# A change to a kernel

A Trainium2 kernel in raw Bass. Each change is traced through the code before it is run; then its result is given, and at the end why.

## The inputs

From the reference program:

~~~python
kernel_name = 'mk_seq_postln_d1_jaxref_r8_398a40'
~~~

The reference program's inputs, by name, type and shape:

~~~text
L0_attn_x: float32 [2, 1024, 128]
L0_attn_wq: float32 [128, 128]
L0_attn_wk: float32 [128, 128]
L0_attn_wv: float32 [128, 128]
L0_attn_wgq: float32 [128, 64]
L0_attn_wgk: float32 [128, 64]
L0_attn_wgv: float32 [128, 64]
L0_attn_r_out_w: float32 [64, 128]
L0_attn_gate_local_w: float32 [16, 8]
L0_attn_gate_remote_w: float32 [16, 8]
L0_attn_w_out: float32 [128, 128]
L0_ffn_w1_w: float32 [512, 128]
L0_ffn_w1_s: float32 [512]
L0_ffn_w2_w: float32 [512, 128]
L0_ffn_w2_s: float32 [512]
L0_ffn_h1_w: float32 [512, 512]
L0_ffn_h1_s: float32 [512]
L0_ffn_h2_w: float32 [512, 512]
L0_ffn_h2_s: float32 [512]
L0_ffn_w3_w: float32 [128, 512]
L0_ffn_w3_s: float32 [128]
~~~

## The kernel

This version passes the check below.

~~~python
from contextlib import ExitStack
import numpy as np
import concourse.bass as bass
from concourse import mybir
F32 = mybir.dt.float32
BF16 = mybir.dt.bfloat16
F32R = mybir.dt.float32r
I32 = mybir.dt.int32
ALU = mybir.AluOpType
ACT = mybir.ActivationFunctionType
AX = mybir.AxisListType
P = 128
D = 128
W = 32
NA, NC = 4, 4
LC = 2
HD = 8
NL = 64
B, S = 2, 1024
CHUNK = S // NL
TOK = B * S
TILES = TOK // P
BPT = P // W
GT = 4
GROUPS = TILES // GT
GN = GT * P
TPB = S // P
GPB = TPB // GT
GL = GN // CHUNK
HID = 512
M = HID // P
FT = 2
FN = FT * P
FB = TILES // FT
RING = 3
NEG = -1.0e30
FFN_W = (2 * HID, M * HID, M * HID, M * D)
EPS = 1e-5
QK_SCALE = 1.0 / float(np.sqrt(HD))
C_ID, C_WIN, C_WIN0 = 0, 128, 192
C_LAT = 256
LATW = NL + 2 * (S // W - 1)
C_PATT = C_LAT + LATW
C_ONE = C_PATT + 128
C_CM = C_ONE + 32
C_LM = C_CM + NC
C_END = C_LM + LC
def latents(t):
    return GL * ((t // GT) % GPB + 1)
def constants():
    p = np.arange(P)
    a, q = p // 32, p % 32
    c = np.zeros((P, C_END), np.float32)
    c[:, C_ID:C_ID + 128] = np.eye(P)
    j = np.arange(2 * W)
    inside = (j[None] > q[:, None]) & (j[None] <= q[:, None] + W)
    c[:, C_WIN:C_WIN + 64] = np.where(inside, 0.0, NEG)
    c[:, C_WIN0:C_WIN0 + 64] = np.where(inside & (j[None] >= W), 0.0, NEG)
    u = np.arange(LATW) - 2 * (S // W - 1)
    c[:, C_LAT:C_LAT + LATW] = np.where(u[None] <= (q[:, None] // CHUNK), 0.0, NEG)
    cols = np.arange(P)
    same = (a[:, None] == (cols[None] // HD) % NA) & ((q // HD)[:, None] == cols[None] // 32)
    c[:, C_PATT:C_PATT + 128] = same
    c[:, C_ONE:C_ONE + 32] = a[:, None] == (np.arange(32)[None] // HD)
    c[:, C_CM:C_CM + NC] = (q // HD)[:, None] == np.arange(NC)[None]
    c[:, C_LM:C_LM + LC] = (q // HD)[:, None] == np.arange(LC)[None]
    return c
def ring_plan():
    order = []
    for kind, *at in parts_of_work():
        if kind == "proj":
            g, part = at
            order += [(n, g) for n in PROJ[part]]
        elif kind == "flag":
            order.append(("flag", 0))
        elif kind == "ffn":
            order.append(ffn_use(*at))
    return {use: n for n, use in enumerate(order)}
PROJ = (("q", "k"), ("gq", "v"), ("gkv", "zl", "zr"))
FFN_PARTS = (M, 2, 2, 2)
def ffn_use(f, stage, j):
    if stage == 3:
        return ("z", f) if j == 0 else ("zt", f)
    return (("ab", "h1", "h2")[stage], f, j)
def parts_of_work():
    out = [("proj", 0, 0), ("proj", 0, 1), ("proj", 0, 2), ("split", 0), ("scores", 0), ("lscores", 0), ("shift", 0),
           ("split", 1)]
    for t in range(TILES + 2):
        def tile(kind, at):
            return [(kind, at)] if 0 <= at < TILES else []
        def project(part):
            return [("proj", t // GT + 1, part)] if t % GT == GT - 2 and t // GT + 1 < GROUPS else []
        f = t // 2 - 1
        half = t % 2
        def ffn(when, stage, *parts):
            return [("ffn", f, stage, j) for j in parts] if f >= 0 and half == when else []
        out += tile("scores", t + 1) + tile("y_norm", t - 1) + tile("lshift", t)
        out += ffn(1, 2, 0)
        out += project(0) + tile("x1_rows", t - 1) + tile("x1_turn", t - 1)
        out += tile("turn", t) + tile("x1_lo", t - 1) + tile("lturn", t)
        out += tile("lscores", t + 1) + project(1)
        out += ffn(0, 0, 0, 1, 2, 3) + ffn(1, 2, 1)
        out += tile("shift", t + 1) + tile("pv", t) + project(2) + tile("weigh", t)
        out += ffn(0, 1, 0) + ffn(1, 3, 0)
        out += tile("rem", t)
        out += ffn(0, 1, 1)
        out += tile("y", t)
        out += ffn(1, 3, 1)
        if t == 0:
            out += [("check", 0), ("split", 2), ("check", 1), ("split", 3)]
        if t == 1:
            out += [("check", 2), ("check", 3), ("flag",)]
    return out
def seq_block(nc, x_rows, x_cols, proj_w, gates_w, r_out_w, out_w, ffn_w0, ffn_w1, ffn_w2, ffn_w3, scales, consts, out):
    ffn_w = (ffn_w0, ffn_w1, ffn_w2, ffn_w3)
    plan = ring_plan()
    use_at = {n: use for use, n in plan.items()}
    work = parts_of_work()
    with ExitStack() as ctx:
        def sb(name, shape, dt=F32):
            return ctx.enter_context(nc.sbuf_tensor(name, shape, dt))
        def ps(name, shape):
            return ctx.enter_context(nc.psum_tensor(name, shape, F32))
        sems = {}
        def sem(name):
            if name not in sems:
                sems[name] = ctx.enter_context(nc.semaphore(name))
            return sems[name]
        scores_ps = ps("scores_ps", [P, 2, 512])
        lscores_ps = ps("lscores_ps", [P, BPT, LC, NL])
        pv_ps = ps("pv_ps", [P, 4, 128])
        mix_ps = ps("mix_ps", [P, 512])
        ring = [ps(f"ring{i}", [P, 512]) for i in range(RING)]
        cst = sb("cst", [P, C_END])
        xT = [sb(f"xT{i}", [P, GN]) for i in range(2)]
        xr = [sb(f"xr{i}", [P, GT, D]) for i in range(2)]
        wp = sb("wp", [P, 6, 128])
        gw = sb("gw", [P, 2])
        row = sb("row", [LC * 32, 128])
        wo = sb("wo", [P, 128])
        wraw = [sb(f"wraw{i}", [P, max(FFN_W)]) for i in range(2)]
        w_hi = [sb(f"w_hi{i}", [P, n], F32R) for i, n in enumerate(FFN_W)]
        w_lo = [sb(f"w_lo{i}", [P, n], F32R) for i, n in enumerate(FFN_W)]
        w_max = sb("w_max", [P, len(FFN_W) + 1])
        flag_max = sb("flag_max", [1, 1])
        flag = sb("flag", [1, 1], I32)
        sc = sb("sc", [P, 4 * M + 1])
        idb = sb("idb", [P, 128], BF16)
        maskb = sb("maskb", [P, 128 + LATW], BF16)
        gpat = sb("gpat", [P, 2, 128])
        negh = sb("negh", [P, FT])
        qa = sb("qa", [P, NA, GN])
        gqa = sb("gqa", [P, NA, GN])
        kc = sb("kc", [P, NC, W + GN])
        vx = [sb(f"vx{i}", [P, GN // W, NC, NA, HD]) for i in range(2)]
        gate = [sb(f"gate{i}", [P, 2, GN]) for i in range(2)]
        qt = sb("qt", [P, GN])
        xpool = sb("xpool", [P, GL])
        gvt = sb("gvt", [P, GL])
        gvr = sb("gvr", [P, 32])
        gkc = [sb(f"gkc{i}", [P, LC, NL]) for i in range(2)]
        gvx = [sb(f"gvx{i}", [P, NL // 32, LC, NA, HD]) for i in range(2)]
        mx = sb("mx", [P, BPT * NC])
        lmx = sb("lmx", [P, BPT * LC])
        pr = [sb(f"pr{i}", [P, BPT, NC, 2 * W]) for i in range(2)]
        lpr = [sb(f"lpr{i}", [P, BPT, LC, NL]) for i in range(2)]
        prT = sb("prT", [P, NC, BPT, 2 * W])
        lprT = sb("lprT", [P, LC, 2, BPT, 32])
        rden = sb("rden", [P, 128])
        rlden = sb("rlden", [64, 128])
        loc = sb("loc", [P, 128])
        remp = sb("remp", [64, 128])
        rmt = sb("rmt", [P, 128])
        comb = sb("comb", [P, 128])
        res = sb("res", [P, GT, D])
        st = sb("st", [P, GT, 6])
        mv = sb("mv", [P, GT, 2])
        ve = sb("ve", [P, GT])
        rs = sb("rs", [P, GT])
        x1 = [sb(f"x1_{i}", [P, GT, D]) for i in range(2)]
        x1_hi = sb("x1_hi", [P, GN], F32R)
        x1_lo = sb("x1_lo", [P, GN], F32R)
        silu = [sb(f"silu{i}", [P, FN]) for i in range(2)]
        hf = [sb(f"hf{i}", [P, 2, FN]) for i in range(2)]
        h_hi = [sb(f"h_hi{i}", [P, M, FN], F32R) for i in range(2)]
        h_lo = [sb(f"h_lo{i}", [P, M, FN], F32R) for i in range(2)]
        zs = sb("zs", [P, FN])
        res2 = sb("res2", [P, FT, D])
        st2 = sb("st2", [P, FT, 6])
        mv2 = sb("mv2", [P, FT, 2])
        ve2 = sb("ve2", [P, FT])
        rs2 = sb("rs2", [P, FT])
        fin = [sb(f"fin{i}", [P, FT, D]) for i in range(2)]
        ident = cst[:, C_ID:C_ID + 128]
        ones_a = cst[:, C_ONE:C_ONE + 32]
        s_h = [sc[:, (2 + i) * M:(3 + i) * M] for i in range(2)]
        s_dn = sc[:, 4 * M:4 * M + 1]
        def bank(use):
            return ring[plan[use] % RING]
        def wait_full(eng, use):
            eng.wait_ge(sem(f"{use[0]}_mm"), number(use) + 1)
        def number(use):
            kind, g, *j = use
            return g * {"ab": M, "h1": 2, "h2": 2}[kind] + j[0] if j else g
        def wait_free(pe, use):
            n = plan[use] - RING
            if n < 0:
                return
            kind, g, *j = use_at[n]
            u = number(use_at[n]) + 1
            readers = {
                "q": (("qa_ready", NA * u), ("qt_ready", u)),
                "gq": (("gqa_ready", NA * u),),
                "k": (("kc_ready", NC * u),),
                "gkv": (("gkc_ready", LC * u), ("gvt_ready", u)),
                "v": (("vx_ready", NA * u),),
                "zl": (("gate_ready", 2 * u - 1),),
                "zr": (("gate_ready", 2 * u),),
                "ab": (("hf_ready", chunk(g, 0, j[0]) + 1),) if j else (),
                "h1": (("hf_ready", chunk(g, 1, 2 * j[0]) + 2),) if j else (),
                "h2": (("hf_ready", chunk(g, 2, 2 * j[0]) + 2),) if j else (),
                "flag": (("flag_max_ready", 1),),
                "z": (("zs_ready", u),),
                "zt": (("res2_ready", u),),
            }[kind]
            for name, value in readers:
                pe.wait_ge(sem(name), value)
        def chunk(f, stage, m):
            return (3 * f + stage) * M + m
        block = ctx.enter_context(nc.Block())
        @block.sync
        def _(sp):
            def load_x_cols(g):
                if g >= 2:
                    sp.wait_ge(sem("v_mm"), g - 1)
                    sp.wait_ge(sem("xpool_ready"), g - 1)
                sp.dma_start(xT[g % 2][:, :], x_cols[:, g * GN:(g + 1) * GN]).then_inc(sem(f"xT_in{g % 2}"), 16)
            def load_x_rows(g):
                if g >= 2:
                    sp.wait_ge(sem("res_ready"), GT * (g - 1))
                sp.dma_start(xr[g % 2][:, :, :], x_rows.rearrange("(t p) d -> p t d", p=P)[:, g * GT:(g + 1) * GT, :]).then_inc(
                    sem(f"xr_in{g % 2}"), 16)
            def load_ffn(i):
                if i >= 2:
                    sp.wait_ge(sem("w_lo_ready"), i - 1)
                sp.dma_start(wraw[i % 2][:, 0:FFN_W[i]], ffn_w[i]).then_inc(sem(f"wraw_in{i % 2}"), 16)
            def store(f):
                sp.wait_ge(sem("fin_ready"), FT * (f + 1))
                sp.dma_start(out.rearrange("(t p) d -> p t d", p=P)[:, f * FT:(f + 1) * FT, :],
                             fin[f % 2][:, :, :]).then_inc(sem(f"out_done{f % 2}"), 16)
            sp.dma_start(wp[:, :, :], proj_w).then_inc(sem("wp_in"), 16)
            load_x_cols(0)
            sp.dma_start(cst[:, :], consts).then_inc(sem("cst_in"), 16)
            sp.dma_start(gw[:, :], gates_w).then_inc(sem("gw_in"), 16)
            sp.dma_start(sc[:, :], scales).then_inc(sem("sc_in"), 16)
            load_ffn(0)
            load_ffn(1)
            load_x_cols(1)
            load_x_rows(0)
            sp.dma_start(row[:, :], r_out_w).then_inc(sem("row_in"), 16)
            sp.dma_start(wo[:, :], out_w).then_inc(sem("wo_in"), 16)
            load_ffn(2)
            load_ffn(3)
            load_x_rows(1)
            for g in range(2, GROUPS):
                load_x_cols(g)
                load_x_rows(g)
                for f in range(2 * g - 4, 2 * g - 2):
                    store(f)
            for f in range(2 * GROUPS - 4, FB):
                store(f)
            for i in range(2):
                sp.wait_ge(sem(f"out_done{i}"), 16 * FB // 2)
        @block.gpsimd
        def _(pool):
            for i in range(2):
                pool.memset(vx[i][:, :, :, :, :], 0.0).then_inc(sem("vx_zero"), 1)
            pool.memset(negh[:, :], -0.5).then_inc(sem("negh_set"), 1)
            def front(g):
                if g >= 1:
                    pool.wait_ge(sem("scores_done"), GT * g)
                if g % GPB:
                    pool.wait_ge(sem("kc_ready"), NC * g)
                    pool.tensor_copy(kc[:, :, 0:W], kc[:, :, GN:GN + W]).then_inc(sem("k_front"), 1)
                else:
                    pool.memset(kc[:, :, 0:W], 0.0).then_inc(sem("k_front"), 1)
            def rstd(i, n, var, power, rec, signal):
                pool.wait_ge(sem(var), i + 1)
                if i == 0:
                    pool.wait_ge(sem("negh_set"), 1)
                pool.tensor_tensor(rec, power, negh[:, 0:n], ALU.pow).then_inc(sem(signal), 1)
            def split_w(i):
                n = FFN_W[i]
                pool.wait_ge(sem("w_hi_ready"), i + 1)
                pool.tensor_tensor(w_lo[i][:, :], wraw[i % 2][:, 0:n], w_hi[i][:, :].bitcast(F32), ALU.subtract).then_inc(
                    sem("w_lo_ready"), 1)
            def split_h(f, stage, j):
                pair = chunk(f, stage, 2 * j) // 2
                o = stage % 2
                pool.wait_ge(sem("hi_ready"), pair + 1)
                pool.tensor_tensor(h_lo[o][:, 2 * j:2 * j + 2, :], hf[pair % 2][:, :, :], h_hi[o][:, 2 * j:2 * j + 2, :].bitcast(F32),
                                   ALU.subtract).then_inc(sem("lo_ready"), 1)
            for kind, *at in work:
                if kind == "proj" and at[1] == 0:
                    front(at[0])
                elif kind == "split":
                    split_w(at[0])
                elif kind == "ffn":
                    f, stage, j = at
                    if stage == 0 and j % 2:
                        split_h(f, stage, j // 2)
                    elif stage in (1, 2):
                        split_h(f, stage, j)
                    elif stage == 3 and j == 1:
                        rstd(f, FT, "var2_ready", ve2[:, :], rs2[:, :], "rstd2_ready")
                elif kind == "y_norm":
                    i = at[0] % GT
                    rstd(at[0], 1, "var_ready", ve[:, i:i + 1], rs[:, i:i + 1], "rstd_ready")
        @block.scalar
        def _(act):
            def proj(g, part):
                if part == 0:
                    wait_full(act, ("q", g))
                    if g == 0:
                        act.wait_ge(sem("q_zero"), 1)
                    else:
                        act.wait_ge(sem("scores_done"), GT * g)
                    for a in range(NA):
                        r = slice(32 * a, 32 * a + 32)
                        act.activation(qa[r, a, :], bank(("q", g))[r, :], ACT.Copy, scale=QK_SCALE).then_inc(sem("qa_ready"), 1)
                    if g >= 1:
                        act.wait_ge(sem("zr_mm"), g)
                    act.activation(qt[:, :], bank(("q", g))[:, :], ACT.Copy).then_inc(sem("qt_ready"), 1)
                elif part == 1:
                    wait_full(act, ("gq", g))
                    if g == 0:
                        act.wait_ge(sem("q_zero"), 2)
                    else:
                        act.wait_ge(sem("lscores_done"), GT * g)
                    for a in range(NA):
                        r = slice(32 * a, 32 * a + 32)
                        act.activation(gqa[r, a, :], bank(("gq", g))[r, :], ACT.Copy, scale=QK_SCALE).then_inc(sem("gqa_ready"), 1)
                else:
                    if g >= 2:
                        act.wait_ge(sem("comb_ready"), GT * (g - 1))
                    for i, z in enumerate(("zl", "zr")):
                        wait_full(act, (z, g))
                        act.activation(gate[g % 2][:, i, :], bank((z, g))[:, :], ACT.Tanh, scale=0.5).then_inc(sem("gate_ready"), 1)
            def exp(t):
                act.wait_ge(sem("sub_ready"), t + 1)
                v = pr[t % 2][:, :, :, :]
                act.activation(v, v, ACT.Exp).then_inc(sem("exp_ready"), 1)
            def latent_exp(t):
                act.wait_ge(sem("lsub_ready"), t + 1)
                v = lpr[t % 2][:, :, :, 0:latents(t)]
                act.activation(v, v, ACT.Exp).then_inc(sem("lexp_ready"), 1)
            def upper(f, stage, j):
                n = chunk(f, stage, 2 * j)
                act.wait_ge(sem("hf_ready"), n + 2)
                if j == 0 and f >= 1 and stage == 0:
                    act.wait_ge(sem("z_mm"), f)
                elif j == 0 and f >= 1 and stage == 1:
                    act.wait_ge(sem("h2_mm"), 2 * f)
                elif j == 0 and stage == 2:
                    act.wait_ge(sem("h1_mm"), 2 * (f + 1))
                act.activation(h_hi[stage % 2][:, 2 * j:2 * j + 2, :], hf[n // 2 % 2][:, :, :], ACT.Copy).then_inc(sem("hi_ready"), 1)
            def ffn(f, stage, j):
                if stage == 0:
                    u = f * M + j
                    wait_full(act, ("ab", f, j))
                    if u >= 2:
                        act.wait_ge(sem("hf_ready"), chunk((u - 2) // M, 0, (u - 2) % M) + 1)
                    act.activation(silu[u % 2][:, :], bank(("ab", f, j))[:, 0:FN], ACT.Silu,
                                   scale=sc[:, j:j + 1]).then_inc(sem("silu_ready"), 1)
                    if j == 2:
                        upper(f, stage, 0)
                elif stage in (1, 2):
                    n = chunk(f, stage, 2 * j)
                    wait_full(act, (f"h{stage}", f, j))
                    act.wait_ge(sem("lo_ready"), n // 2 - 1)
                    for i in range(2):
                        m = 2 * j + i
                        act.activation(hf[n // 2 % 2][:, i, :], bank((f"h{stage}", f, j))[:, i * FN:(i + 1) * FN], ACT.Gelu,
                                       scale=s_h[stage - 1][:, m:m + 1]).then_inc(sem("hf_ready"), 1)
                    upper(f, stage, j)
                elif j == 0:
                    wait_full(act, ("z", f))
                    if f >= 1:
                        act.wait_ge(sem("zt_mm"), f)
                    act.activation(zs[:, :], bank(("z", f))[:, 0:FN], ACT.Copy, scale=s_dn).then_inc(sem("zs_ready"), 1)
            def x1_hi_cols(t):
                f, i = t // FT, t % GT
                act.wait_ge(sem("x1t_mm"), t + 1)
                if t % FT == 0 and f >= 2:
                    act.wait_ge(sem("ab_mm"), M * (f - 1))
                act.activation(x1_hi[:, i * P:(i + 1) * P], mix_ps[:, 0:P], ACT.Copy).then_inc(sem("x1_hi_ready"), 1)
            def split_w(i):
                n = FFN_W[i]
                act.wait_ge(sem(f"wraw_in{i % 2}"), 16 * (i // 2 + 1))
                act.activation(w_hi[i][:, :], wraw[i % 2][:, 0:n], ACT.Copy).then_inc(sem("w_hi_ready"), 1)
            act.wait_ge(sem("sc_in"), 16)
            for kind, *at in work:
                if kind == "proj":
                    proj(*at)
                elif kind == "lshift":
                    exp(*at)
                    latent_exp(*at)
                elif kind == "ffn":
                    ffn(*at)
                    if at[1:] == [0, M - 1]:
                        upper(at[0], 0, 1)
                elif kind == "x1_turn":
                    x1_hi_cols(*at)
                elif kind == "split":
                    split_w(*at)
        @block.vector
        def _(dve):
            def constants_on_chip():
                dve.memset(qa[:, :, :], 0.0).then_inc(sem("q_zero"), 1)
                dve.memset(gqa[:, :, :], 0.0).then_inc(sem("q_zero"), 1)
                for i in range(2):
                    dve.memset(gvx[i][:, :, :, :, :], 0.0).then_inc(sem("l_zero"), 1)
                dve.wait_ge(sem("cst_in"), 16)
                dve.tensor_copy(idb[:, :], ident).then_inc(sem("masks_ready"), 1)
                dve.tensor_copy(maskb[:, :], cst[:, C_WIN:C_LAT + LATW]).then_inc(sem("masks_ready"), 1)
                dve.wait_ge(sem("gw_in"), 16)
                for i in range(2):
                    dve.tensor_scalar(gpat[:, i, :], cst[:, C_PATT:C_PATT + 128], gw[:, i:i + 1], None,
                                      ALU.mult).then_inc(sem("gpat_ready"), 1)
            def pool_x(g):
                dve.wait_ge(sem(f"xT_in{g % 2}"), 16 * (g // 2 + 1))
                if g >= 1:
                    dve.wait_ge(sem("gkv_mm"), g)
                dve.tensor_reduce(xpool[:, :], xT[g % 2][:, :].rearrange("p (n c) -> p n c", c=CHUNK),
                                  AX.X, ALU.add).then_inc(sem("xpool_ready"), 1)
            def proj(g, part):
                if part == 0:
                    wait_full(dve, ("k", g))
                    dve.wait_ge(sem("k_front"), g + 1)
                    for c in range(NC):
                        dve.tensor_scalar(kc[:, c, W:W + GN], bank(("k", g))[:, :], cst[:, C_CM + c:C_CM + c + 1], None,
                                          ALU.mult).then_inc(sem("kc_ready"), 1)
                    if g == 0:
                        pool_x(0)
                elif part == 1:
                    wait_full(dve, ("v", g))
                    if g == 0:
                        dve.wait_ge(sem("vx_zero"), 2)
                    elif g >= 2:
                        dve.wait_ge(sem("pv_done"), GT * (g - 1) + 1)
                    for a in range(NA):
                        r = slice(32 * a, 32 * a + 32)
                        dve.transpose(vx[g % 2][r, :, :, a, :],
                                      bank(("v", g))[r, :].rearrange("p (b c d) -> p b c d", c=NC, d=HD)).then_inc(sem("vx_ready"), 1)
                else:
                    latents_of(g)
            def latents_of(g):
                b, n0 = g // GPB, (g % GPB) * GL
                wait_full(dve, ("gkv", g))
                if g == 0:
                    dve.wait_ge(sem("l_zero"), 2)
                for c in range(LC):
                    dve.tensor_scalar(gkc[b % 2][:, c, n0:n0 + GL], bank(("gkv", g))[:, 0:GL],
                                      cst[:, C_LM + c:C_LM + c + 1], 1.0 / CHUNK, ALU.mult, ALU.mult).then_inc(sem("gkc_ready"), 1)
                if g >= 1:
                    dve.wait_ge(sem("gvr_ready"), g)
                dve.tensor_scalar(gvt[:, :], bank(("gkv", g))[:, GL:2 * GL], 1.0 / CHUNK, None, ALU.mult).then_inc(sem("gvt_ready"), 1)
                dve.wait_ge(sem("gvt_ready"), g + 1)
                if g >= 1:
                    dve.wait_ge(sem("gvx_ready"), NA * g)
                dve.transpose(gvr[:, :], gvt[:, :]).then_inc(sem("gvr_ready"), 1)
                dve.wait_ge(sem("gvr_ready"), g + 1)
                for a in range(NA):
                    r = slice(32 * a, 32 * a + 32)
                    dve.tensor_copy(gvx[b % 2][r, n0 // 32, :, a, :],
                                    gvr[r, 0:LC * HD].rearrange("p (c d) -> p c d", c=LC)).then_inc(sem("gvx_ready"), 1)
                if g + 1 < GROUPS:
                    pool_x(g + 1)
            def shift(t):
                s = scores_ps[:, :, :].rearrange("p k (r j) -> p (k r) j", j=2 * W)
                dve.wait_ge(sem("scores_done"), t + 1)
                if t >= 1:
                    dve.wait_ge(sem("sub_ready"), t)
                dve.tensor_reduce(mx[:, :], s, AX.X, ALU.max).then_inc(sem("max_ready"), 1)
                dve.wait_ge(sem("max_ready"), t + 1)
                if t >= 2:
                    dve.wait_ge(sem("prT_ready"), t - 1)
                dve.tensor_tensor(pr[t % 2][:, :, :, :].rearrange("p b c j -> p (b c) j"), s,
                                  mx[:, :].unsqueeze(2).to_broadcast([P, BPT * NC, 2 * W]), ALU.subtract).then_inc(sem("sub_ready"), 1)
            def latent_shift(t):
                n = latents(t)
                s = lscores_ps[:, :, :, 0:n].rearrange("p b c n -> p (b c) n")
                dve.wait_ge(sem("lscores_done"), t + 1)
                if t >= 1:
                    dve.wait_ge(sem("lsub_ready"), t)
                dve.tensor_reduce(lmx[:, :], s, AX.X, ALU.max).then_inc(sem("lmax_ready"), 1)
                dve.wait_ge(sem("lmax_ready"), t + 1)
                if t >= 2:
                    dve.wait_ge(sem("lprT_ready"), t - 1)
                dve.tensor_tensor(lpr[t % 2][:, :, :, 0:n].rearrange("p b c n -> p (b c) n"), s,
                                  lmx[:, :].unsqueeze(2).to_broadcast([P, BPT * LC, n]), ALU.subtract).then_inc(sem("lsub_ready"), 1)
            def turn(t):
                dve.wait_ge(sem("exp_ready"), t + 1)
                if t >= 1:
                    dve.wait_ge(sem("pv_done"), t)
                dve.transpose(prT[:, :, :, :].rearrange("p c b j -> p b c j"), pr[t % 2][:, :, :, :]).then_inc(sem("prT_ready"), 1)
            def latent_turn(t):
                dve.wait_ge(sem("lexp_ready"), t + 1)
                if t >= 1:
                    dve.wait_ge(sem("lpv_done"), t)
                n = latents(t) // 32
                for c in range(LC):
                    dve.transpose(lprT[:, c, 0:n, :, :].rearrange("p n b q -> p b n q"),
                                  lpr[t % 2][:, :, c, 0:32 * n].rearrange("p b (n j) -> p b n j", j=32)).then_inc(sem("lprT_ready"), 1)
            def weigh(t):
                g, i = t // GT, t % GT
                dve.wait_ge(sem("lpv_done"), t + 1)
                if t >= 1:
                    dve.wait_ge(sem("remp_ready"), t)
                dve.reciprocal(rlden[:, :], pv_ps[64:128, 2, :]).then_inc(sem("rlden_ready"), 1)
                if t >= 1:
                    dve.wait_ge(sem("loc_ready"), 2 * t)
                dve.reciprocal(rden[:, :], pv_ps[:, 1, :]).then_inc(sem("rden_ready"), 1)
                dve.wait_ge(sem("rlden_ready"), t + 1)
                if t >= 1:
                    dve.wait_ge(sem("rem_mm"), t)
                dve.tensor_tensor(remp[:, :], pv_ps[0:64, 2, :], rlden[:, :], ALU.mult).then_inc(sem("remp_ready"), 1)
                dve.wait_ge(sem("rden_ready"), t + 1)
                if t >= 1:
                    dve.wait_ge(sem("comb_ready"), t)
                dve.tensor_tensor(loc[:, :], pv_ps[:, 0, :], rden[:, :], ALU.mult).then_inc(sem("loc_ready"), 1)
                dve.wait_ge(sem("loc_ready"), 2 * t + 1)
                dve.wait_ge(sem("gate_ready"), 2 * (g + 1))
                cols = slice(i * P, (i + 1) * P)
                dve.scalar_tensor_tensor(out=loc[:, :], in0=gate[g % 2][:, 0, cols], scalar=1.0, in1=loc[:, :],
                                         op0=ALU.add, op1=ALU.mult).then_inc(sem("loc_ready"), 1)
            def combine(t):
                g, i = t // GT, t % GT
                cols = slice(i * P, (i + 1) * P)
                dve.wait_ge(sem("rem_mm"), t + 1)
                if t >= 1:
                    dve.wait_ge(sem("comb_ready"), t)
                dve.scalar_tensor_tensor(out=rmt[:, :], in0=gate[g % 2][:, 1, cols], scalar=1.0, in1=mix_ps[:, 0:P],
                                         op0=ALU.add, op1=ALU.mult).then_inc(sem("rmt_ready"), 1)
                dve.wait_ge(sem("rmt_ready"), t + 1)
                dve.wait_ge(sem("loc_ready"), 2 * t + 2)
                if t >= 1:
                    dve.wait_ge(sem("y_mm"), t)
                dve.tensor_tensor(comb[:, :], loc[:, :], rmt[:, :], ALU.add).then_inc(sem("comb_ready"), 1)
            def norm(i, r, n, stats, mean_var, power, before, after):
                dve.wait_ge(sem(before), i + 1)
                for k in range(n):
                    dve.bn_stats(stats[:, k, :], r[:, k, :]).then_inc(sem(f"{after}_stats"), 1)
                for k in range(n):
                    dve.wait_ge(sem(f"{after}_stats"), i * n + k + 1)
                    dve.bn_aggr(mean_var[:, k, :], stats[:, k, :]).then_inc(sem(f"{after}_aggr"), 1)
                dve.wait_ge(sem(f"{after}_aggr"), (i + 1) * n)
                dve.tensor_scalar(power, mean_var[:, :, 1], EPS, None, ALU.add).then_inc(
                    sem("var_ready" if after == "x1" else "var2_ready"), 1)
            def first_norm(t):
                g, i = t // GT, t % GT
                dve.wait_ge(sem("y_mm"), t + 1)
                if i == 0:
                    dve.wait_ge(sem(f"xr_in{g % 2}"), 16 * (g // 2 + 1))
                if t >= GT:
                    dve.wait_ge(sem("x1_ready"), t - GT + 1)
                dve.scalar_tensor_tensor(out=res[:, i, :], in0=mix_ps[:, 0:D], scalar=0.5, in1=xr[g % 2][:, i, :],
                                         op0=ALU.mult, op1=ALU.add).then_inc(sem("res_ready"), 1)
                norm(t, res[:, i:i + 1], 1, st[:, i:i + 1], mv[:, i:i + 1], ve[:, i:i + 1], "res_ready", "x1")
            def x1_rows(t):
                f, i = t // FT, t % GT
                if f >= 4 and t % FT == 0:
                    dve.wait_ge(sem("res2_ready"), f - 3)
                dve.wait_ge(sem("rstd_ready"), t + 1)
                dve.tensor_scalar(x1[(t // GT) % 2][:, i, :], res[:, i, :], mv[:, i, 0:1], rs[:, i:i + 1],
                                  ALU.subtract, ALU.mult).then_inc(sem("x1_ready"), 1)
            def ffn(f, stage, j):
                if stage == 0:
                    n = chunk(f, 0, j)
                    wait_full(dve, ("ab", f, j))
                    dve.wait_ge(sem("silu_ready"), f * M + j + 1)
                    if n >= 4:
                        dve.wait_ge(sem("lo_ready"), n // 2 - 1)
                    dve.scalar_tensor_tensor(out=hf[n // 2 % 2][:, n % 2, :], in0=bank(("ab", f, j))[:, FN:2 * FN],
                                             scalar=sc[:, M + j:M + j + 1], in1=silu[j % 2][:, :],
                                             op0=ALU.mult, op1=ALU.mult).then_inc(sem("hf_ready"), 1)
                elif stage == 3 and j == 1:
                    t = FT * f
                    wait_full(dve, ("zt", f))
                    if f >= 1:
                        dve.wait_ge(sem("fin_ready"), FT * f)
                    dve.tensor_tensor(res2[:, :, :], bank(("zt", f))[:, 0:FN].rearrange("p (i d) -> p i d", i=FT),
                                      x1[(t // GT) % 2][:, t % GT:t % GT + FT, :], ALU.add).then_inc(sem("res2_ready"), 1)
                    norm(f, res2, FT, st2, mv2, ve2[:, :], "res2_ready", "x2")
                    dve.wait_ge(sem("rstd2_ready"), f + 1)
                    if f >= 2:
                        dve.wait_ge(sem(f"out_done{f % 2}"), 16 * (f // 2))
                    for i in range(FT):
                        dve.tensor_scalar(fin[f % 2][:, i, :], res2[:, i, :], mv2[:, i, 0:1], rs2[:, i:i + 1],
                                          ALU.subtract, ALU.mult).then_inc(sem("fin_ready"), 1)
            def x1_lo_cols(t):
                i = t % GT
                dve.wait_ge(sem("x1_hi_ready"), t + 1)
                cols = slice(i * P, (i + 1) * P)
                dve.tensor_tensor(x1_lo[:, cols], mix_ps[:, 0:P], x1_hi[:, cols].bitcast(F32), ALU.subtract).then_inc(
                    sem("x1_lo_ready"), 1)
            def check_w(i):
                dve.wait_ge(sem("w_lo_ready"), i + 1)
                dve.tensor_reduce(w_max[:, i:i + 1], w_lo[i][:, :].bitcast(F32), AX.X, ALU.max,
                                  apply_absolute_value=True).then_inc(sem("w_max_ready"), 1)
            def flag_rows():
                n = len(FFN_W)
                dve.wait_ge(sem("w_max_ready"), n)
                dve.tensor_reduce(w_max[:, n:n + 1], w_max[:, 0:n], AX.X, ALU.max).then_inc(sem("w_max_ready"), 1)
                wait_full(dve, ("flag", 0))
                dve.tensor_reduce(flag_max[:, :], bank(("flag", 0))[0:1, 0:P], AX.X, ALU.max).then_inc(sem("flag_max_ready"), 1)
                dve.wait_ge(sem("flag_max_ready"), 1)
                dve.tensor_scalar(flag[:, :], flag_max[:, :], 0.0, None, ALU.is_gt).then_inc(sem("flag_ready"), 1)
            constants_on_chip()
            dve.wait_ge(sem("sc_in"), 16)
            for kind, *at in work:
                if kind == "proj":
                    proj(*at)
                elif kind == "shift":
                    shift(*at)
                elif kind == "lshift":
                    latent_shift(*at)
                elif kind == "ffn":
                    ffn(*at)
                elif kind == "weigh":
                    weigh(*at)
                elif kind == "rem":
                    combine(*at)
                elif kind == "y_norm":
                    first_norm(*at)
                elif kind == "x1_rows":
                    x1_rows(*at)
                elif kind == "x1_lo":
                    x1_lo_cols(*at)
                elif kind == "turn":
                    turn(*at)
                elif kind == "lturn":
                    latent_turn(*at)
                elif kind == "check":
                    check_w(*at)
                elif kind == "flag":
                    flag_rows()
        @block.tensor
        def _(pe):
            def proj(g, part):
                cols = xT[g % 2][:, :]
                if part == 0:
                    pe.wait_ge(sem(f"xT_in{g % 2}"), 16 * (g // 2 + 1))
                for kind in PROJ[part]:
                    if kind == "gkv":
                        pe.wait_ge(sem("xpool_ready"), g + 1)
                    elif kind == "zl":
                        pe.wait_ge(sem("qt_ready"), g + 1)
                        if g == 0:
                            pe.wait_ge(sem("gpat_ready"), 2)
                    wait_free(pe, (kind, g))
                    o = bank((kind, g))
                    if kind == "gkv":
                        pe.matmul(o[:, 0:GL], wp[:, 4, :], xpool[:, :], start=True, stop=True)
                        mm = pe.matmul(o[:, GL:2 * GL], wp[:, 5, :], xpool[:, :], start=True, stop=True)
                    elif kind in ("zl", "zr"):
                        mm = pe.matmul(o[:, :], gpat[:, ("zl", "zr").index(kind), :], qt[:, :], start=True, stop=True)
                    else:
                        mm = pe.matmul(o[:, :], wp[:, {"q": 0, "k": 1, "v": 2, "gq": 3}[kind], :], cols, start=True, stop=True)
                    mm.then_inc(sem(f"{kind}_mm"), 1)
            def scores(t):
                g, i = t // GT, t % GT
                if t == 0:
                    pe.wait_ge(sem("masks_ready"), 2)
                if t >= 1:
                    pe.wait_ge(sem("sub_ready"), t)
                if i == 0:
                    pe.wait_ge(sem("qa_ready"), NA * (g + 1))
                    pe.wait_ge(sem("kc_ready"), NC * (g + 1))
                    pe.wait_ge(sem("k_front"), g + 1)
                first = t % TPB == 0
                for k in range(2):
                    if k == 0 and first:
                        for b in range(2):
                            m = maskb[:, 64 * (1 - b):64 * (1 - b) + 64].unsqueeze(1).to_broadcast([P, NC, 2 * W])
                            pe.matmul(scores_ps[:, 0, 256 * b:256 * b + 256], idb[:, :], m, start=(b == 0), stop=False,
                                      skip_group_check=True)
                    else:
                        m = maskb[:, 0:64].unsqueeze(1).to_broadcast([P, 2 * NC, 2 * W])
                        pe.matmul(scores_ps[:, k, :], idb[:, :], m, start=True, stop=False, skip_group_check=True)
                    for b in range(2):
                        w = (i * BPT + 2 * k + b) * W
                        for a in range(NA):
                            mm = pe.matmul(scores_ps[32 * a:32 * a + 32, k, 256 * b:256 * b + 256], qa[:, a, w:w + W],
                                           kc[:, :, w:w + 2 * W], start=False, stop=True, skip_group_check=True)
                mm.then_inc(sem("scores_done"), 1)
            def latent_scores(t):
                g, i = t // GT, t % GT
                if t >= 1:
                    pe.wait_ge(sem("lsub_ready"), t)
                if i == 0:
                    pe.wait_ge(sem("gqa_ready"), NA * (g + 1))
                    pe.wait_ge(sem("gkc_ready"), LC * (g + 1))
                n = latents(t)
                for b in range(BPT):
                    u = 2 * (S // W - 1) - 2 * ((t % TPB) * BPT + b)
                    m = maskb[:, 128 + u:128 + u + n].unsqueeze(1).to_broadcast([P, LC, n])
                    pe.matmul(lscores_ps[:, b, :, 0:n], idb[:, :], m, start=(b == 0), stop=False, skip_group_check=True)
                for b in range(BPT):
                    w = (i * BPT + b) * W
                    for a in range(NA):
                        mm = pe.matmul(lscores_ps[32 * a:32 * a + 32, b, :, 0:n], gqa[:, a, w:w + W],
                                       gkc[(g // GPB) % 2][:, :, 0:n], start=False, stop=True, skip_group_check=True)
                mm.then_inc(sem("lscores_done"), 1)
            def pv(t):
                g, i = t // GT, t % GT
                pe.wait_ge(sem("prT_ready"), t + 1)
                if i == 0:
                    pe.wait_ge(sem("vx_ready"), NA * (g + 1))
                if t >= 1:
                    pe.wait_ge(sem("remp_ready"), t)
                    pe.wait_ge(sem("loc_ready"), 2 * t)
                flat = prT[:, :, :, :].rearrange("p c b j -> p c (b j)")
                for kb in range(-1, BPT):
                    if kb < 0 and t % TPB == 0:
                        continue
                    lo, hi = max(0, kb * 64 + 32), min(256, kb * 64 + 96)
                    if kb < 0:
                        v = vx[g % 2][:, i * BPT - 1] if i else vx[(g - 1) % 2][:, GN // W - 1]
                        lo, hi = 0, 32
                    else:
                        v = vx[g % 2][:, i * BPT + kb]
                    q0 = 32 * max(kb, 0)
                    for c in range(NC):
                        pe.matmul(pv_ps[32 * c:32 * c + 32, 0, q0:q0 + hi - lo], v[:, c, :, :], flat[:, c, lo:hi],
                                  start=(kb == -1 or (kb == 0 and t % TPB == 0)), stop=True, skip_group_check=True)
                halves = prT[:, :, :, :].rearrange("p c b (h q) -> p c h b q", h=2)
                for h in range(2):
                    for c in range(NC):
                        mm = pe.matmul(pv_ps[32 * c:32 * c + 32, 1, :], ones_a, halves[:, c, h, :, :],
                                       start=False, stop=True, skip_group_check=True)
                mm.then_inc(sem("pv_done"), 1)
                pe.wait_ge(sem("lprT_ready"), LC * (t + 1))
                if i == 0:
                    pe.wait_ge(sem("gvx_ready"), NA * (g + 1))
                for n in range(latents(t) // 32):
                    for c in range(LC):
                        r = lprT[:, c, n, :, :].rearrange("p b q -> p (b q)")
                        pe.matmul(pv_ps[32 * c:32 * c + 32, 2, :], gvx[(g // GPB) % 2][:, n, c, :, :], r,
                                  start=False, stop=True, skip_group_check=True)
                        mm = pe.matmul(pv_ps[64 + 32 * c:96 + 32 * c, 2, :], ones_a, r,
                                       start=False, stop=True, skip_group_check=True)
                mm.then_inc(sem("lpv_done"), 1)
            def remote(t):
                if t == 0:
                    pe.wait_ge(sem("row_in"), 16)
                else:
                    pe.wait_ge(sem("x1_lo_ready"), t)
                pe.wait_ge(sem("remp_ready"), t + 1)
                pe.matmul(mix_ps[:, 0:P], row[:, :], remp[:, :], start=True, stop=True).then_inc(sem("rem_mm"), 1)
            def y(t):
                if t == 0:
                    pe.wait_ge(sem("wo_in"), 16)
                pe.wait_ge(sem("rmt_ready"), t + 1)
                pe.wait_ge(sem("comb_ready"), t + 1)
                pe.matmul(mix_ps[:, 0:D], comb[:, :], wo[:, :], start=True, stop=True).then_inc(sem("y_mm"), 1)
            def x1_turn(t):
                pe.wait_ge(sem("res_ready"), t + 1)
                pe.wait_ge(sem("x1_ready"), t + 1)
                pe.transpose(mix_ps[:, 0:P], x1[(t // GT) % 2][:, t % GT, :], ident).then_inc(sem("x1t_mm"), 1)
            def products(o, w, cols, hi, lo, first):
                for k, c in enumerate(cols):
                    if first is not None and k % 2 == 0:
                        pe.wait_ge(sem("hi_ready"), first + k // 2 + 1)
                    pe.matmul(o, w_hi[w][:, c], hi[k], start=(k == 0), stop=False)
                for k, c in enumerate(cols):
                    if first is not None and k % 2 == 0:
                        pe.wait_ge(sem("lo_ready"), first + k // 2 + 1)
                    if k == len(cols) - 1:
                        with pe.If(general[0] != 0):
                            for i, ci in enumerate(cols):
                                pe.matmul(o, w_lo[w][:, ci], hi[i], start=False, stop=False)
                                pe.matmul(o, w_lo[w][:, ci], lo[i], start=False, stop=False)
                    mm = pe.matmul(o, w_hi[w][:, c], lo[k], start=False, stop=(k == len(cols) - 1))
                return mm
            def ffn(f, stage, j):
                use = ffn_use(f, stage, j)
                if stage == 0:
                    if j == 0:
                        pe.wait_ge(sem("x1_hi_ready"), FT * (f + 1))
                        pe.wait_ge(sem("x1_lo_ready"), FT * (f + 1))
                    wait_free(pe, use)
                    x = slice((f % 2) * FN, (f % 2 + 1) * FN)
                    for i in range(2):
                        c = i * HID + j * P
                        mm = products(bank(use)[:, i * FN:(i + 1) * FN], 0, [slice(c, c + P)], [x1_hi[:, x]], [x1_lo[:, x]], None)
                    mm.then_inc(sem("ab_mm"), 1)
                elif stage < 3 or j == 0:
                    wait_free(pe, use)
                    src, n = (stage - 1) % 2, HID if stage < 3 else D
                    for i in range(2 if stage < 3 else 1):
                        m = 2 * j + i
                        cols = [slice(k * n + m * P, k * n + (m + 1) * P) for k in range(M)]
                        first = chunk(f, stage - 1, 0) // 2 if m == 0 else None
                        mm = products(bank(use)[:, i * FN:(i + 1) * FN], stage, cols, [h_hi[src][:, k, :] for k in range(M)],
                                      [h_lo[src][:, k, :] for k in range(M)], first)
                    mm.then_inc(sem(f"{use[0]}_mm"), 1)
                else:
                    pe.wait_ge(sem("zs_ready"), f + 1)
                    wait_free(pe, use)
                    for i in range(FT):
                        mm = pe.transpose(bank(use)[:, i * P:(i + 1) * P], zs[:, i * P:(i + 1) * P], ident)
                    mm.then_inc(sem("zt_mm"), 1)
            general = []
            def flag_load():
                pe.wait_ge(sem("w_max_ready"), len(FFN_W) + 1)
                wait_free(pe, ("flag", 0))
                n = len(FFN_W)
                pe.transpose(bank(("flag", 0))[0:1, 0:P], w_max[:, n:n + 1], ident).then_inc(sem("flag_mm"), 1)
                pe.wait_ge(sem("flag_ready"), 1)
                general.append(pe.value_load(flag[0:1, 0:1], min_val=0, max_val=1))
            pe.wait_ge(sem("wp_in"), 16)
            for kind, *at in work:
                if kind == "proj":
                    proj(*at)
                elif kind == "scores":
                    scores(*at)
                elif kind == "lscores":
                    latent_scores(*at)
                elif kind == "ffn":
                    ffn(*at)
                elif kind == "pv":
                    pv(*at)
                elif kind == "rem":
                    remote(*at)
                elif kind == "y":
                    y(*at)
                elif kind == "x1_turn":
                    x1_turn(*at)
                elif kind == "flag":
                    flag_load()
def kernel(**inputs):
    import concourse.bacc as bacc
    from concourse.bass_utils import run_bass_kernel_spmd
    f = {k: np.asarray(v) for k, v in inputs.items()}
    x = f["L0_attn_x"].reshape(TOK, D)
    def pad(w):
        o = np.zeros((D, NA, 32), w.dtype)
        o[:, :, 0:LC * HD] = w.reshape(D, NA, LC * HD)
        return o.reshape(D, 128)
    def rows(w, n):
        return w.reshape(NA, n, HD, -1).transpose(1, 0, 2, 3).reshape(NA * n * HD, -1)
    def chunks(w):
        return w.T.reshape(M, P, -1).transpose(1, 0, 2).reshape(P, -1)
    def col(v):
        return v.reshape(-1, P).T
    a, h = "L0_attn_", "L0_ffn_"
    arrays = {
        "x_rows": x,
        "x_cols": x.T,
        "proj_w": np.stack([f[a + "wq"], f[a + "wk"], f[a + "wv"]] + [pad(f[a + n]) for n in ("wgq", "wgk", "wgv")], 1),
        "gates_w": np.stack([f[a + "gate_local_w"].reshape(P), f[a + "gate_remote_w"].reshape(P)], 1),
        "r_out_w": rows(rows(f[a + "r_out_w"], LC).T, NC).T,
        "out_w": rows(f[a + "w_out"], NC),
        "ffn_w0": np.concatenate([f[h + "w1_w"].T, f[h + "w2_w"].T], 1),
        "ffn_w1": chunks(f[h + "h1_w"]),
        "ffn_w2": chunks(f[h + "h2_w"]),
        "ffn_w3": chunks(f[h + "w3_w"]),
        "scales": np.concatenate([col(f[h + n]) for n in ("w1_s", "w2_s", "h1_s", "h2_s", "w3_s")], 1),
        "consts": constants(),
    }
    nc = bacc.Bacc("TRN2", target_bir_lowering=False, num_devices=1)
    arrays = {k: np.ascontiguousarray(v) for k, v in arrays.items()}
    args = [nc.dram_tensor(k, v.shape, mybir.dt.from_np(v.dtype), kind="ExternalInput").ap() for k, v in arrays.items()]
    args.append(nc.dram_tensor("out", (TOK, D), F32, kind="ExternalOutput").ap())
    seq_block(nc, *args)
    r = run_bass_kernel_spmd(nc, [arrays], core_ids=[0])
    return r.results[0]["out"].reshape(B, S, D)
~~~

## The check

Each version is built for the chip and then run in the instruction-level simulator with its race detector on. The run must end, and the outputs must be finite and agree with the reference within bounds. A version can fail by a data race, a semaphore race, a deadlock, NaN or inf, wrong values, a read of memory that it has not written, or a refusal by the build. The simulator fills memory that was never written with NaN and refuses most reads of bytes that still belong to an earlier tile. The race detector takes semaphore waits and drains, with what follows from them, as order. Queue order serves between TensorE's matmuls and transposes, except in the row-tile case below; on another engine it does not order a compute instruction's write after an earlier compute instruction's read, whatever the distance. It also counts as data races, when nothing orders them, two engines on one PSUM bank and 32-partition quadrant, reads included; two matmuls from different row tiles of one tiling mode into one bank and quadrant; and two Pool instructions in which different Q7 cores both read or both write the same 16 partitions, the cores being counted from each operand's start partition. A wait on an engine's compute instruction covers its earlier compute instructions. Most reads of SBUF or PSUM bytes last written under another tensor's name are refused, padding included.

## Change 1, to the kernel above

~~~diff
--- before.py
+++ after.py
@@ -75,37 +75,36 @@
             order.append(("flag", 0))
         elif kind == "ffn":
             order.append(ffn_use(*at))
-    return {use: n for n, use in enumerate(order)}
-PROJ = (("q", "k"), ("gq", "v"), ("gkv", "zl", "zr"))
-FFN_PARTS = (M, 2, 2, 2)
+    return {use: n for n, use in enumerate(u for u in order if u)}
+PROJ = (("q", "k"), ("gq", "gkv"), ("v", "zl", "zr"))
 def ffn_use(f, stage, j):
     if stage == 3:
-        return ("z", f) if j == 0 else ("zt", f)
+        return (("z", f), ("zt", f), None)[j]
     return (("ab", "h1", "h2")[stage], f, j)
 def parts_of_work():
     out = [("proj", 0, 0), ("proj", 0, 1), ("proj", 0, 2), ("split", 0), ("scores", 0), ("lscores", 0), ("shift", 0),
            ("split", 1)]
-    for t in range(TILES + 2):
+    for t in range(TILES + 4):
         def tile(kind, at):
             return [(kind, at)] if 0 <= at < TILES else []
-        def project(part):
-            return [("proj", t // GT + 1, part)] if t % GT == GT - 2 and t // GT + 1 < GROUPS else []
-        f = t // 2 - 1
-        half = t % 2
-        def ffn(when, stage, *parts):
-            return [("ffn", f, stage, j) for j in parts] if f >= 0 and half == when else []
-        out += tile("scores", t + 1) + tile("y_norm", t - 1) + tile("lshift", t)
-        out += ffn(1, 2, 0)
-        out += project(0) + tile("x1_rows", t - 1) + tile("x1_turn", t - 1)
+        def project(tile_of_group, part):
+            return [("proj", t // GT + 1, part)] if t % GT == tile_of_group and t // GT + 1 < GROUPS else []
+        def ffn(stage, *parts, half, lag=0):
+            f = t // 2 - 1 - lag
+            return [("ffn", f, stage, j) for j in parts] if t % 2 == half and 0 <= f < FB else []
+        out += project(3, 1)
+        out += tile("scores", t + 1) + tile("y_norm", t - 1) + tile("lshift", t) + tile("x1_rows", t - 1) + tile("x1_turn", t - 1)
+        out += ffn(3, 0, half=0, lag=1) + ffn(1, 1, half=1) + project(2, 0)
         out += tile("turn", t) + tile("x1_lo", t - 1) + tile("lturn", t)
-        out += tile("lscores", t + 1) + project(1)
-        out += ffn(0, 0, 0, 1, 2, 3) + ffn(1, 2, 1)
-        out += tile("shift", t + 1) + tile("pv", t) + project(2) + tile("weigh", t)
-        out += ffn(0, 1, 0) + ffn(1, 3, 0)
+        out += tile("lscores", t + 1)
+        out += ffn(0, 0, 1, 2, 3, half=0) + ffn(3, 1, half=1, lag=1)
+        out += tile("shift", t + 1) + tile("pv", t) + tile("weigh", t)
+        out += ffn(3, 2, half=1, lag=1)
+        out += ffn(1, 0, half=0) + ffn(2, 0, half=1)
+        out += project(3, 2)
         out += tile("rem", t)
-        out += ffn(0, 1, 1)
+        out += ffn(2, 1, half=1)
         out += tile("y", t)
-        out += ffn(1, 3, 1)
         if t == 0:
             out += [("check", 0), ("split", 2), ("check", 1), ("split", 3)]
         if t == 1:
@@ -435,14 +434,14 @@
                                   AX.X, ALU.add).then_inc(sem("xpool_ready"), 1)
             def proj(g, part):
                 if part == 0:
+                    if g == 0:
+                        pool_x(0)
                     wait_full(dve, ("k", g))
                     dve.wait_ge(sem("k_front"), g + 1)
                     for c in range(NC):
                         dve.tensor_scalar(kc[:, c, W:W + GN], bank(("k", g))[:, :], cst[:, C_CM + c:C_CM + c + 1], None,
                                           ALU.mult).then_inc(sem("kc_ready"), 1)
-                    if g == 0:
-                        pool_x(0)
-                elif part == 1:
+                elif part == 2:
                     wait_full(dve, ("v", g))
                     if g == 0:
                         dve.wait_ge(sem("vx_zero"), 2)
@@ -592,6 +591,7 @@
                     dve.tensor_tensor(res2[:, :, :], bank(("zt", f))[:, 0:FN].rearrange("p (i d) -> p i d", i=FT),
                                       x1[(t // GT) % 2][:, t % GT:t % GT + FT, :], ALU.add).then_inc(sem("res2_ready"), 1)
                     norm(f, res2, FT, st2, mv2, ve2[:, :], "res2_ready", "x2")
+                elif stage == 3 and j == 2:
                     dve.wait_ge(sem("rstd2_ready"), f + 1)
                     if f >= 2:
                         dve.wait_ge(sem(f"out_done{f % 2}"), 16 * (f // 2))
@@ -805,7 +805,7 @@
                         mm = products(bank(use)[:, i * FN:(i + 1) * FN], stage, cols, [h_hi[src][:, k, :] for k in range(M)],
                                       [h_lo[src][:, k, :] for k in range(M)], first)
                     mm.then_inc(sem(f"{use[0]}_mm"), 1)
-                else:
+                elif j == 1:
                     pe.wait_ge(sem("zs_ready"), f + 1)
                     wait_free(pe, use)
                     for i in range(FT):
~~~

### Trace

1. The hunks in order.
 - `ring_plan`: drops `None` uses.
 - `PROJ`: `gkv` moves to part 1, `v` to part 2.
 - `ffn_use`: `None` for stage 3, j=2.
 - `parts_of_work`: the loop runs to `TILES + 4`; group projections sit at t%4 = 2 (part 0) and 3 (parts 1, 2); FFN stage 3 lags by one pair and has three parts; the sections are reordered.
 - DVE `proj`: `pool_x(0)` goes first; `v` is taken at part 2, so part 1 falls to `latents_of`.
 - DVE `ffn`: the `fin` writes (semaphores `rstd2_ready`, `out_done`, `fin_ready`) move from j=1 to j=2.
 - PE `ffn`: `else` becomes `elif j == 1`.
 The sync, Pool and scalar blocks are untouched.

2. Does `None` reach a bank lookup? `ring_plan` filters it with `if u`. On PE, `use = ffn_use(f, 3, 2)` is None, and neither `elif stage < 3 or j == 0` nor `elif j == 1` matches. ACT handles stage 3 only for j=0, Pool only for j=1, and DVE at j=2 uses no bank. This closes.

3. Do the parts meet their handlers? PE runs `PROJ[part]`. ACT part 1 handles `gq`, and its `else` handles zl/zr; both kinds are still in those parts. DVE part 1 goes to `latents_of` (gkv), part 2 to the `v` transposes. Every kind has its reader in the same part. The ring order follows `work`, as PE's issue order does.

4. Ring, first trips: t=2 issues q1, k1, ab0 to ab3, h1_0; t=3 issues gq1, gkv1, h1_1, h2_0, v1, zl1, zr1, h2_1. gq1 takes the bank of ab2 and waits `hf_ready` for it; gkv1 takes that of ab3. These come from DVE's stage 0 at t=2, ahead of its t=3 work. No cycle there.

5. Are buffers overwritten early? `qa` of group 1 waits `scores_done >= 4`; scores(3) stands earlier in t=2. `gqa` waits `lscores_done >= 4`; lscores(3) is in t=2. `vx[0]` for group 2 waits `pv_done >= 5`, and pv(7) precedes part 2 in t=7. `gkc` for group 1 writes columns 32:64 while lscores(0..3) read 0:32, and batch 1 uses the other buffer. The data hazards here close by these waits.

6. FFN buffers: for pair f, stage 0 and h1_0 run at t=2f+2, h1_1, h2_0 and h2_1 at 2f+3, z at 2f+4, zt and fin at 2f+5. z(f-1) stands ahead of stage 0 of f in the same t, so `act.wait_ge(sem("z_mm"), f)` in `upper` can be met and still protects `h_hi[0]`. `zs` waits `zt_mm >= f`; zt(f-1) lies one tile earlier. `x1` reuse keeps `res2_ready >= f - 3`: x1_rows of pair 4 runs at t=9, res2(0) at t=5. `res2` waits `fin_ready >= FT * f`, the previous pair's fin. `rs2` is rewritten by Pool only after `var2_ready` of f, which DVE raises after that wait. The last loop trip, t=19, gives stage 3 of f=7, so all eight pairs finish.

7. xT and xpool: `load_x_cols(g)` waits `v_mm >= g-1` and `xpool_ready >= g-1`. `v` is the last of q, k, gq, v on PE, so its increment covers the others; MATMULs complete in program order according to the Trainium skill's TensorE page. No overwrite of a live xT results.

8. Can each xT load be issued in time for its reader? The end of `latents_of(g)` runs `pool_x(g + 1)`, which waits `xT_in{(g+1)%2}`. At t=3, `latents_of(1)` calls `pool_x(2)`: `xT_in0 >= 32`. SP issues load 2 after v(0), with only earlier loads ahead of it. It is met.

9. For the next group, t=7 has 7%4 = 3, so `project(3, 1)` opens t=7 with ("proj", 2, 1). DVE runs `latents_of(2)`, then `pool_x(3)`, whose first line needs `xT_in1 >= 16 * (3 // 2 + 1)` = 32. Load 1 gave 16; only `load_x_cols(3)` gives the rest.

10. What stands ahead of that load on SP? In the loop `for g in range(2, GROUPS)` the g=2 trip runs `load_x_cols(2)`, `load_x_rows(2)` (needs `res_ready >= 4`, produced by y_norm(3) at t=4), then `for f in range(2 * g - 4, 2 * g - 2)`: `store(0)` and `store(1)`. `store(1)` waits `fin_ready >= FT * 2` = 4. Only afterwards comes g=3 with `load_x_cols(3)`.

11. Where is fin(1) made? `ffn(3, 2, half=1, lag=1)` gives f = t//2 - 2. At t=5, f=0, which brings `fin_ready` to 2. At t=7, f=1, after `weigh(7)`, which brings it to 4. This entry comes after ("proj", 2, 1) in the t=7 list, and both belong to the same DVE stream, whose waits are in order.

12. The cycle is therefore closed: DVE in `pool_x(3)` waits for xT load 3; SP waits at `store(1)` for `fin_ready` 4; those two increments stand behind DVE's wait. No other engine increments `fin_ready` or `xT_in1`. Before the change, `pool_x(3)` ran at t=6 while fin(1) ran at t=5, so the order held.

13. Could something else fail earlier? `pool_x(0)` placed before the `k` wait needs only `xT_in0`. The `gkv` wait on `xpool_ready >= g+1` is met by the previous group's `pool_x`. `flag` still precedes the first `products` (t=1 against t=2). Operands, shapes and memory are unchanged, so the build has nothing new to refuse.

14. Weighing: the cycle at t=7 depends on no timing, only on stream order in DVE and SP. The earlier places close by their waits. The forecast is a hang in the simulator, with DVE stuck before group 3's pooling.

Verdict before the run: it deadlocks (chance of passing: 3 in 100).

### Result

The version deadlocked.

~~~text
DeadlockException: Deadlock detected!
simulate(): machine quiescent with 18 timeline(s) still parked — deadlock:
  core 0 I-1322: parked on SemWait { wait: SyncWait { sync_type: semaphore, id: 107, ant_name: Some("xT_in1"), wait_mode: sem_ge_imm, wait_value: Some(32), wait_reg: None }, receive_overhead_ns: 11 }
  core 0 I-162: parked on SemWait { wait: SyncWait { sync_type: semaphore, id: 123, ant_name: Some("var_ready"), wait_mode: sem_ge_imm, wait_value: Some(7), wait_reg: None }, receive_overhead_ns: 35 }
  core 0 I-3432: parked on SemWait { wait: SyncWait { sync_type: semaphore, id: 115, ant_name: Some("res_ready"), wait_mode: sem_ge_imm, wait_value: Some(7), wait_reg: None }, receive_overhead_ns: 12 }
[cut]
~~~

## Trying a fix

Steps 9 to 12 found this fault: the message's `xT_in1` wait for 32 is `pool_x(3)`, behind which `store(1)` holds load 3. The `var_ready` and `res_ready` waits for 7 belong to the later `y_norm(6)`. Load 3 must precede `store(1)`; holding each second store back one group supplies that.

~~~diff
--- before.py
+++ after.py
@@ -265,7 +265,7 @@
                 load_x_cols(g)
                 load_x_rows(g)
-                for f in range(2 * g - 4, 2 * g - 2):
+                for f in range(max(0, 2 * g - 5), 2 * g - 3):
                     store(f)
-            for f in range(2 * GROUPS - 4, FB):
+            for f in range(2 * GROUPS - 5, FB):
                 store(f)
             for i in range(2):
~~~

SP now issues `store(0)` after t=5, then `load_x_cols(3)`, so `pool_x(3)` at t=7 can proceed. `load_x_rows(3)` needs `res_ready` 8 from t=8, before `store(1)`; fin(3) needs that store only at t=11. The loops still cover stores 0 to 7 once each, in order. Buffer guards and memory are unchanged. The remaining risk is a later race that the deadlock hid; the traced waits make it small. Chance of passing: 90 in 100.

The patched version passed the check.

The run confirms that this SP order ends the deadlock and hides no second fault from the check; the patched version was not run on a chip. It cures the fault. "holding each second store back one group" is wrong: only `store(1)` changes place in SP's stream, and `store(3)` still follows `store(2)`. It gives up an early `store(1)`, which now waits for `res_ready` 8. Nor "must" load 3 move: by the code, calling `pool_x(g + 1)` in DVE's part 2, which stands after `ffn(3, 2, half=1, lag=1)`, would also break this cycle; that was not run. The `res_ready` wait for 7 is not in `y_norm(6)`: it is PE's, in `x1_turn(6)`, and `y_norm(6)` on DVE would meet it.

## Why change 1 failed

Waits in one stream are met in order, so a load behind `store(1)` on SP can be issued only once fin(1) is made. The order of the loop `for g in range(2, GROUPS)` therefore asks that fin(1) stand ahead of `pool_x(3)` in DVE's stream. Before the change it did, one tile earlier. A chip would hang too: the Trainium skill's page on debugging hangs lists an unsatisfiable set of semaphore waits as a cause.

The trace in hindsight. Steps 9 to 12 decided it, and they hold. The message confirms the DVE side; SP's entry is not among the printed ones, so its part rests on the code and on the patched version, which changes SP's order alone and passes. The failing run did not reach the end of t=7. The patched version did run the later tiles, so its pass bears out the forecast of steps 2 to 8 and 13 that nothing else fails in this check. The trace named no second fault.

To carry over. When a change delays an output's production or moves a load's consumer in one engine's stream, walk the DMA-issuing queue as well: a load placed behind a store's wait cannot start until that store's producer has run, so that producer must stand before the load's first consumer.
